# A change to a kernel

A Trainium2 kernel in raw Bass for eight cores. Each change is traced through the code before it is run; then its result is given, and at the end why.

## The inputs

From the reference program:

~~~python
kernel_name = 'mk_seq_postln_d1_jaxref_r4_db0c2b'
~~~

The reference program's inputs, by name, type and shape, before any split over the cores:

~~~text
L0_attn_hidden_states: float32 [2, 2048, 512]
L0_attn_Wq: float32 [512, 512]
L0_attn_bq: float32 [512]
L0_attn_Wk: float32 [256, 512]
L0_attn_bk: float32 [256]
L0_attn_Wv: float32 [256, 512]
L0_attn_bv: float32 [256]
L0_attn_Wo: float32 [512, 512]
L0_attn_bo: float32 [512]
L0_attn_rand_matrix: float32 [16, 32]
L0_ffn_gate_W_packed: int32 [4096, 256]
L0_ffn_gate_scales: float32 [4096, 16]
L0_ffn_up_W_packed: int32 [4096, 256]
L0_ffn_up_scales: float32 [4096, 16]
L0_ffn_down_W_packed: int32 [512, 2048]
L0_ffn_down_scales: float32 [512, 128]
~~~

## The kernel

This version passes the check below. Parts that the changes do not touch are left out, as marked.

~~~python
from contextlib import ExitStack
import concourse.bass as bass
from concourse import mybir
ALU = mybir.AluOpType
ACT = mybir.ActivationFunctionType
AX = mybir.AxisListType
F32 = mybir.dt.float32
F16 = mybir.dt.float16
I32 = mybir.dt.int32
U16 = mybir.dt.uint16
U8 = mybir.dt.uint8
F8 = mybir.dt.float8e5
P = 128
CORES = 8
HID = 512
HEADS = 16
KV_HEADS = 8
GROUP = HEADS // KV_HEADS
D = HID // HEADS
E = D // 2
BATCH = 2
SEQ = 2048
TOKENS = BATCH * SEQ
MLP = 4096
TB = TOKENS // CORES
QUARTERS = SEQ // TB
TT = TB // P
KT = HID // P
KVW = KV_HEADS * D
QKV = HID + 2 * KVW
HALF_HEADS = HEADS // 2
HALF_ROWS = TB // 2
QK_JOBS = (KVW + HID) // P
JOBS_OF = (range(0, 4), range(4, 6))
NORM_HEADS = KV_HEADS + HEADS
FIRST_HEADS = KV_HEADS + HALF_HEADS
UNITS = 2 * TT
CH = 512
CHUNKS = MLP // CH
NT = CH // P
UC = 512
UNIT_KINDS = (("hidden", 0), ("hidden", 1), ("hidden", 2), ("down", 0), ("hidden", 3), ("down", 1))
UPC = len(UNIT_KINDS)
ALL_UNITS = CHUNKS * UPC
UW = 2 * UC
WBUF = UPC * 2 * UW
HALVES = ((0, 0), (0, 1), (1, 0))
W_SCALE = 256.0
X1_SCALE = 1024.0
FFN_SCALE = 256.0
INTER_SCALE = 0.25
G_SCALE = X1_SCALE * FFN_SCALE
FP4_BITS = 2.0 ** 14
LN_EPS = 1e-5
NORM_EPS = 1e-6
TWO_PI = 6.283185307179586
HALF_TURN = 3.1415925
ROUND = 1.5 * 2.0 ** 23
GELU_C = 0.7978845608028654
GELU_A = 0.044715
RSQRT_SEED = float(0x5F3759DF - (2 << 23) - (1 << 31))
WARM_UPS = 10
PAIRS = HALF_HEADS * KV_HEADS
SCORE_SCALE = -2.0 * GROUP / D
SCORE_SHIFT = GROUP * E / D / SCORE_SCALE
O_SCALE = 8.0
ATT_SCALE = SCORE_SCALE / (O_SCALE * W_SCALE)
C_IDENT = 0
C_ONES4 = C_IDENT + P
ONES_AT = FIRST_HEADS - 4
C_SIGN = C_ONES4 + 2 * FIRST_HEADS - 4
C_BIAS = C_SIGN + 1
C_END = C_BIAS + QK_JOBS
S_SUM, S_MEAN, S_SQUARES, S_VAR, S_ROOT, S_STEP, S_DEV, S_VAR64, S_SHIFT, S_EPS, S_END = range(0, 44, 4)
BOTH = ((0, HALF_ROWS), (HALF_ROWS, TB))
HALF_TURNS_FROM = 0
TURNS = ([(0, nt, lo, hi) for lo, hi in BOTH for nt in range(NT)] +
# ... lines 78 to 80 left out
LAST = len(TURNS)
def downs_before(turn):
    return sum((hi - lo) // P for _, _, lo, hi in TURNS[:max(turn, 0)])
def last_turn(chunk, row=None):
    return max(t for t, (c, _, lo, hi) in enumerate(TURNS) if c == chunk and (row is None or lo <= row < hi))
def turn_that_held(turn):
    _, nt, lo, hi = TURNS[turn]
    return max((t for t in range(turn) if TURNS[t][1] == nt and TURNS[t][2] < hi and lo < TURNS[t][3]), default=-1)
def unit_of(chunk, kind, n):
    return chunk * UPC + UNIT_KINDS.index((kind, n))
def units_of_turn(turn):
    return UNIT_PLAN.get(turn, ())
class Own:
    def __init__(self, eng, sem):
        self.eng, self.sem, self.n = eng, sem, 0
    def tick(self, ins):
        ins.then_inc(self.sem, 1)
        self.n += 1
    def wait(self, but=0):
        self.eng.wait_ge(self.sem, self.n - but)
    def done(self, ins):
        self.tick(ins)
        self.wait()
def build(nc, xblk, x_rows, wqkv_d, wo_d, r_d, consts_d, bv_d, bo_d, table_d, codes_d, scales_d, out):
    with ExitStack() as ctx:
        def sb(name, cols, dt=F32):
            return ctx.enter_context(nc.sbuf_tensor(name, [P, cols], dt))
        def sem(name):
            return ctx.enter_context(nc.semaphore(name))
        def carve(t, off, cols, dt=F32):
            size = 2 if t.dtype == F16 else 4
            nbytes = cols * (2 if dt in (F16, U16) else 4)
            v = t[:, off // size:(off + nbytes) // size]
            return v if t.dtype == dt else v.bitcast(dt)
        WCOLS = QKV // 2
        PART = KT * WCOLS
        ZA = sb("zone_a", HALF_HEADS * KV_HEADS * TT * D)
        ZB = sb("zone_b", QK_JOBS * 3 * TB)
        ZC = sb("zone_c", 2 * 2 * PART, F16)
        ZD = sb("zone_d", 4 * HALF_HEADS * KV_HEADS * E)
        W0 = sb("weights_0", WBUF, F16)
        XT = sb("x_transposed", 2 * KT * TB, F16)
        WO = sb("wo_rows", KT * HID)
        XROWS = sb("rows", TT * HID)
        TAB = sb("rotary_table", 2 * TB)
        ANG = sb("angles", 512 + TT * KV_HEADS * E + HALF_HEADS * E)
        V = sb("values", TT * KVW)
        OT = sb("o_transposed", 2 * KT * P)
        CODES = sb("code_ring", 2 * UC, I32)
        SCL = sb("scale_ring", 2 * UC)
        C8 = sb("codes8", 2 * UC, U8)
        BITS = sb("fp4_bits", 2 * UW, U8)
        SIGN = sb("fp4_sign", UW, U8)
# ... lines 134 to 137 left out
        MISC = sb("misc", sum(n for _, n in misc_cols))
# ... lines 139 to 148 left out
        score = part_of["score"].rearrange("p (u n) -> p u n", u=UNITS)
# ... lines 150 to 161 left out
        dif = ZD[:, :].rearrange("p (u n) -> p u n", u=4)
# ... lines 163 to 174 left out
        def heads_of(half):
            return 4 * len(JOBS_OF[half])
        def unit_weights(u, half):
            base = ((u % UPC) * 2 + half) * UW
            return weights[(u // UPC) % 3][:, base:base + UW]
        def hidden_weight(c, m, kt, half, nt):
            base = (kt % 2) * UC + (kt // 2 * 2 + m) * P
            return unit_weights(unit_of(c, "hidden", nt), half)[:, base:base + P]
        def down_weight(c, nt, half):
            return unit_weights(unit_of(c, "down", nt // 2), half)[:, (nt % 2) * UC:(nt % 2 + 1) * UC]
        def two(t, n, cols):
            return t[:, (n % 2) * cols:(n % 2 + 1) * cols]
        def by_nibble(v):
            return v.rearrange("p (n c) -> p n c", n=2)
        bank = [ctx.enter_context(nc.psum_tensor(f"bank{b}", [P, 512], F32))[:, :] for b in range(8)]
# ... lines 190 to 202 left out
        x_hi, x_lo = sem("x_hi"), sem("x_lo")
        wqkv_hi, wqkv_lo = sem("wqkv_hi"), sem("wqkv_lo")
        prepared = sem("prepared")
        job_ready, rotated = sem("job_ready"), sem("rotated")
        value_ready, value_used = sem("value_ready"), sem("value_used")
        squared = sem("squared")
        norm_summed, norm_ready, norm_turned = sem("norm_summed"), sem("norm_ready"), sem("norm_turned")
        norm_used = sem("norm_inverted")
        feat_ready, feat_used = sem("feat_ready"), sem("feat_used")
        dif_ready, dif_ready_pool, dif_used = sem("dif_ready"), sem("dif_ready_pool"), sem("dif_used")
        pool_angles_ready = sem("pool_angles_ready")
        sin_ready, sin2_ready = sem("sin_ready"), sem("sin2_ready")
        score_ready = sem("score_ready")
        prod_ready, prod_ready_pool = sem("prod_ready"), sem("prod_ready_pool")
        sum_ready = sem("sum_ready")
        ot_hi, ot_kept, ot_lo, ot_lo_pool = sem("ot_hi"), sem("ot_kept"), sem("ot_lo"), sem("ot_lo_pool")
        wo_scaled, wo_hi, wo_lo = sem("wo_scaled"), sem("wo_hi"), sem("wo_lo")
        att_ready, x1_ready, tr_ready = sem("att_ready"), sem("x1_ready"), sem("tr_ready")
        x1_hi, x1_lo = sem("x1_hi"), sem("x1_lo")
        c8_ready, w32_ready = sem("c8_ready"), sem("w32_ready")
        weight_hi, weight_lo = sem("weight_hi"), sem("weight_lo")
        gate_ready, up_ready = sem("gate_ready"), sem("up_ready")
        gate_squared, z_ready, tanh_ready = sem("gate_squared"), sem("z_ready"), sem("tanh_ready")
        inter_ready, inter_hi, inter_lo = sem("inter_ready"), sem("inter_hi"), sem("inter_lo")
        down_ready = sem("down_ready")
        mean_ready, spread_ready = sem("mean_ready"), sem("spread_ready")
        deviation_ready, x1_shift_ready = sem("deviation_ready"), sem("x1_shift_ready")
        shift_ready, out_ready, out_shifted = sem("shift_ready"), sem("out_ready"), sem("out_shifted")
        out_written = sem("out_written")
        own_sem, own_dq_sem = sem("vector_own"), sem("vector_own_dequant")
        block = ctx.enter_context(nc.Block())
        def ge(eng, semaphore, value):
            if value > 0:
                eng.wait_ge(semaphore, value)
        def stat_of(base, of_rows):
            return stat[:, base + of_rows.start:base + of_rows.stop]
        def raw_score(u):
            if u in POOL_UNITS:
                return score[:, u, :]
            at = DVE_UNITS.index(u)
            return score_bank[:, at * PAIRS:(at + 1) * PAIRS]
        def product_operands(n):
            rt, tt = divmod(n, TT)
            half, quarter = divmod(rt, 2)
            shape = [P, HALF_HEADS // 2, KV_HEADS, D]
            heads = slice(quarter * (HALF_HEADS // 2), (quarter + 1) * (HALF_HEADS // 2))
            return (prod[half][:, heads, :, tt, :],
                    raw_score(half * TT + tt).rearrange("p (h g) -> p h g", g=KV_HEADS)[:, heads, :].unsqueeze(3)
                    .to_broadcast(shape),
                    val[:, tt, :].rearrange("p (g d) -> p g d", d=D).unsqueeze(1).to_broadcast(shape))
        def difference_operands(u, queries):
            shape = [P, HALF_HEADS, KV_HEADS, E]
            return (dif[:, u % 4, :].rearrange("p (h g e) -> p h g e", h=HALF_HEADS, g=KV_HEADS),
                    queries.rearrange("p (h e) -> p h e", e=E).unsqueeze(2).to_broadcast(shape),
                    key_angles[:, u % TT, :].rearrange("p (g e) -> p g e", e=E).unsqueeze(1).to_broadcast(shape))
        def differences_by_vector(below):
            return below - sum(1 for u in POOL_DIFFERENCES if u < below)
        def products_by(pool, below):
            order = [n for step, n in (POOL_ORDER if pool else VECTOR_ORDER) if step == "product"]
            return max(i + 1 for i, n in enumerate(order) if n < below)
        @block.sync
        def _(sp):
            def load_weights(c, k):
                sp.dma_start(wraw[:, c, k, :], wqkv_d[c, k]).then_inc(wraw_loaded[c][k], 16)
# ... lines 267 to 272 left out
            def load_unit(u):
                ge(sp, c8_ready, u - 1)
                sp.dma_start(two(CODES, u, UC), codes_d[u]).then_inc(codes_loaded[u % 2], 16)
                ge(sp, w32_ready, u - 1)
                sp.dma_start(two(SCL, u, UC), scales_d[u]).then_inc(scales_loaded[u % 2], 16)
            load_unit(0)
# ... lines 279 to 286 left out
            for rt in range(TT):
                if rt == TT - 1:
                    sp.wait_ge(out_ready, 1)
                else:
                    sp.wait_ge(out_shifted, rt + 1)
                sp.dma_start(out[rt * P:(rt + 1) * P, :], rows[:, rt, :]).then_inc(out_written, 16)
            sp.wait_ge(out_written, 16 * TT)
        @block.gpsimd
        def _(pool):
            def x_low(k):
                pool.wait_ge(x_hi, k + 1)
                nc.gpsimd.tensor_tensor(xt[:, 1, k, :], xs[:, k, :], xt[:, 0, k, :], ALU.subtract).then_inc(x_lo, 1)
            def rows_bias(rt):
                if rt == 0:
                    pool.wait_ge(biases_loaded, 16 * 2)
                    pool.wait_ge(rows_loaded, 16)
                nc.gpsimd.tensor_tensor(rows[:, rt, :], rows[:, rt, :], bo, ALU.add).then_inc(rows_biased, 1)
            for k in range(KT):
                x_low(k)
            def product(n):
                rt, tt = divmod(n, TT)
                pool.wait_ge(score_ready, POOL_UNITS.index(rt // 2 * TT + tt) + 1)
                pool.wait_ge(value_used, tt // 2 + 1)
                to, scores, values = product_operands(n)
                nc.gpsimd.tensor_tensor(to, scores, values, ALU.mult).then_inc(prod_ready_pool, 1)
            def difference(u):
                pool.wait_ge(pool_angles_ready, 1)
                to, of_queries, of_keys = difference_operands(u, pool_queries)
                nc.gpsimd.tensor_tensor(to, of_queries, of_keys, ALU.subtract).then_inc(dif_ready_pool, 1)
            def wo_low(_):
                pool.wait_ge(wo_hi, 1)
                nc.gpsimd.tensor_tensor(wo_halves[:, 1], wo, wo_halves[:, 0], ALU.subtract).then_inc(wo_lo, 1)
            def turned_low(rt):
                pool.wait_ge(ot_kept, rt - TT // 2 + 1)
                nc.gpsimd.tensor_tensor(ot[:, rt % 2, 1, :], ot32[:, rt % 2, :], ot[:, rt % 2, 0, :],
                                        ALU.subtract).then_inc(ot_lo_pool, 1)
            steps = {"wo_low": wo_low, "turned_low": turned_low, "rows_bias": rows_bias, "product": product, "dif": difference}
            for step, n in POOL_ORDER:
                steps[step](n)
        @block.scalar
        def _(act):
            def weights_high(c, k):
                act.wait_ge(wraw_loaded[c][k], 16)
                nc.scalar.activation(wqkv[:, c, 0, k, :], wraw[:, c, k, :], ACT.Copy, scale=W_SCALE).then_inc(wqkv_hi, 1)
            def square(k):
                act.wait_ge(job_ready, k + 1)
                nc.scalar.activation(squares[:, k, :], job[k], ACT.Square, bias=biases[:, k:k + 1]).then_inc(squared, 1)
            def root(half):
                act.wait_ge(norm_summed, half + 1)
                count = heads_of(half)
                nc.scalar.activation(roots[0:count, :], norm_bank[0:count, :], ACT.Sqrt).then_inc(norm_ready, 1)
            def sine(u):
                if u in POOL_DIFFERENCES:
                    act.wait_ge(dif_ready_pool, 1)
                else:
                    act.wait_ge(dif_ready, differences_by_vector(u + 1))
                nc.scalar.activation(dif[:, u % 4, :], dif[:, u % 4, :], ACT.Sin, scale=HALF_TURN).then_inc(sin_ready, 1)
                act.wait_ge(sin_ready, u + 1)
                nc.scalar.activation(dif[:, u % 4, :], dif[:, u % 4, :], ACT.Square).then_inc(sin2_ready, 1)
            def rescore(u):
                act.wait_ge(dif_used, u + 1)
                nc.scalar.activation(score[:, u, :], score[:, u, :], ACT.Copy,
                                     bias=SCORE_SHIFT).then_inc(score_ready, 1)
            def wo_split(k):
                if k == 0:
                    act.wait_ge(wo_loaded, 16)
                    act.wait_ge(value_ready, 2)
                    act.wait_ge(job_ready, QK_JOBS)
                nc.scalar.activation(wo[:, k, :], wo[:, k, :], ACT.Copy, scale=W_SCALE).then_inc(wo_scaled, 1)
                act.wait_ge(wo_scaled, k + 1)
                last = nc.scalar.activation(wo_halves[:, 0, k, :], wo[:, k, :], ACT.Copy)
                if k == KT - 1:
                    last.then_inc(wo_hi, 1)
            def turned(rt):
                act.wait_ge(sum_ready, rt + 1)
                ge(act, att_ready, rt - 1)
                nc.scalar.activation(ot[:, rt % 2, 0, :], row_bank[rt], ACT.Copy, scale=O_SCALE).then_inc(ot_hi, 1)
                if rt >= TT // 2:
                    nc.scalar.activation(ot32[:, rt % 2, :], row_bank[rt], ACT.Copy, scale=O_SCALE).then_inc(ot_kept, 1)
            def keep_high(rt):
                act.wait_ge(tr_ready, rt + 1)
                nc.scalar.activation(xt[:, 0, :, rt * P:(rt + 1) * P], row_bank[rt].rearrange("p (k n) -> p k n", k=KT),
                                     ACT.Copy, scale=X1_SCALE).then_inc(x1_hi, 1)
            def narrow(u):
                act.wait_ge(codes_loaded[u % 2], 16 * (u // 2 + 1))
                ge(act, w32_ready, u - 1)
                nc.scalar.activation(two(C8, u, UC),
                                     two(CODES, u, UC).bitcast(U8).rearrange("p (n four) -> p n four", four=4)[:, :, 0],
                                     ACT.Copy).then_inc(c8_ready, 1)
            def weight_high(u):
                act.wait_ge(w32_ready, u + 1)
                chunk = u // UPC
                if u % UPC == 0:
                    if chunk == 1:
                        act.wait_ge(sum_ready, TT // 2)
                    elif chunk == 2:
                        act.wait_ge(sum_ready, TT)
                    elif chunk >= 3:
                        act.wait_ge(down_ready, downs_before(last_turn(chunk - 3) + 1))
                nc.scalar.activation(unit_weights(u, 0), two(W32, u, UW), ACT.Copy).then_inc(weight_hi, 1)
            def gate_square(t):
                _, _, lo, hi = TURNS[t]
                act.wait_ge(gate_ready, t + 1)
                ge(act, inter_ready, t - 1)
                nc.scalar.activation(zbuf[:, t % 2, lo:hi], gate[t % 2][:, lo:hi], ACT.Square,
                                     scale=GELU_A ** 0.5 / G_SCALE).then_inc(gate_squared, 1)
            def tanh(t):
                _, _, lo, hi = TURNS[t]
                act.wait_ge(z_ready, t + 1)
                nc.scalar.activation(zbuf[:, t % 2, lo:hi], zbuf[:, t % 2, lo:hi], ACT.Tanh,
                                     scale=GELU_C / G_SCALE).then_inc(tanh_ready, 1)
            def spread(n):
                norm, rt = divmod(n, TT)
                act.wait_ge(mean_ready, n + 1)
                nc.scalar.activation(row_bank[rt], rows[:, rt, :], ACT.Square, bias=stat[:, S_MEAN + rt:S_MEAN + rt + 1],
                                     accum_out=stat[:, S_SQUARES + rt:S_SQUARES + rt + 1]).then_inc(spread_ready, 1)
            def deviation(of_rows, norm):
                act.wait_ge(spread_ready, norm * TT + of_rows.stop)
                nc.scalar.activation(stat_of(S_DEV, of_rows), stat_of(S_SQUARES, of_rows), ACT.Sqrt,
                                     bias=stat[:, S_EPS:S_EPS + 1], scale=4.0 / HID).then_inc(deviation_ready, 1)
            def standardise_x1(rt):
                act.wait_ge(x1_shift_ready, 1)
                nc.scalar.activation(rows[:, rt, :], rows[:, rt, :], ACT.Identity, bias=stat[:, S_SHIFT + rt:S_SHIFT + rt + 1],
                                     scale=stat[:, S_ROOT + rt:S_ROOT + rt + 1]).then_inc(x1_ready, 1)
            def standardise(rt):
                act.wait_ge(shift_ready, rt // 2 + 1)
                nc.scalar.activation(rows[:, rt, :], rows[:, rt, :], ACT.Identity, bias=stat[:, S_SHIFT + rt:S_SHIFT + rt + 1],
                                     scale=stat[:, S_ROOT + rt:S_ROOT + rt + 1]).then_inc(out_shifted, 1)
            def inter_high(t):
                _, nt, lo, hi = TURNS[t]
                act.wait_ge(inter_ready, t + 1)
                ge(act, down_ready, downs_before(turn_that_held(t) + 1))
                nc.scalar.activation(inter[:, nt, 0, lo:hi], inter32[:, t % 2, lo:hi], ACT.Copy).then_inc(inter_hi, 1)
            for k in range(KT):
                act.wait_ge(x_loaded[k], 16)
                nc.scalar.activation(xt[:, 0, k, :], xs[:, k, :], ACT.Copy).then_inc(x_hi, 1)
                weights_high(0, k)
            steps = {"square": square, "root": root, "sine": sine, "rescore": rescore, "wo_split": wo_split, "turned": turned,
                     "keep_high": keep_high, "narrow": narrow, "whi": weight_high, "spread": spread, "deviation": lambda half: deviation(range(2 * half, 2 * half + 2), 0), "x1": standardise_x1,
                     "weights_high": lambda k: weights_high(1, k), "prepared": lambda _: act.wait_ge(prepared, 2)}
            for step, n in SCALAR_ORDER:
                steps[step](n)
            for t in range(LAST):
                for step, n in SCALAR_EARLY.get(t, ()):
                    steps[step](n)
                units = units_of_turn(t)
                for u in units:
                    narrow(u)
                gate_square(t)
                for u in units_of_turn(t - 1)[-1:]:
                    weight_high(u)
                tanh(t)
                for step, n in SCALAR_BETWEEN.get(t, ()):
                    steps[step](n)
                inter_high(t)
                for u in units[:-1]:
# ... lines 443 to 445 left out
            for rt in (2, 3):
                spread(TT + rt)
                deviation(range(rt, rt + 1), 1)
            standardise(2)
        @block.vector
        def _(dve):
            own = Own(dve, own_sem)
            own_dq = Own(dve, own_dq_sem)
            def weights_low(c, k):
                dve.wait_ge(wqkv_hi, c * KT + k + 1)
                nc.vector.scalar_tensor_tensor(wqkv[:, c, 1, k, :], wraw[:, c, k, :], W_SCALE, wqkv[:, c, 0, k, :],
                                               ALU.mult, ALU.subtract).then_inc(wqkv_lo, 1)
            def prepare(_):
                dve.wait_ge(constants_loaded, 16 * 2)
                nc.vector.tensor_scalar(biases, cst[:, C_BIAS:C_END], W_SCALE, None, ALU.mult).then_inc(prepared, 1)
                nc.vector.tensor_scalar(rdir[:, 4 * E:], rdir[:, 4 * E:], cst[:, C_SIGN:C_SIGN + 1], None,
                                        ALU.mult).then_inc(prepared, 1)
                dve.wait_ge(prepared, 2)
            def rotate(k):
                if k == 0:
                    dve.wait_ge(table_loaded, 16)
                dve.wait_ge(squared, k + 1)
                for c in range(2):
                    last = nc.vector.scalar_tensor_tensor(ring32[k][:, c * TB:(c + 1) * TB], job[k], biases[:, k:k + 1],
                                                          tab[:, c, :], ALU.add, ALU.mult)
                last.then_inc(rotated, 1)
            def value(pair):
                if pair == 0:
                    dve.wait_ge(biases_loaded, 16 * 2)
                dve.wait_ge(value_ready, pair + 1)
                nc.vector.scalar_tensor_tensor(
                    val[:, 2 * pair:2 * pair + 2, :], value_bank[pair].rearrange("p (t n) -> p t n", t=2), 1.0 / W_SCALE,
                    bv.unsqueeze(1).to_broadcast([P, 2, KVW]), ALU.mult, ALU.add).then_inc(value_used, 1)
            def norm_inverse(half):
                dve.wait_ge(norm_turned, half + 1)
                r = norms[half]
                own.done(nc.vector.tensor_scalar(
                    r, norm_bank[:, 0:TT * heads_of(half)].rearrange("p (t n) -> p t n", t=TT),
                    NORM_EPS * W_SCALE, TWO_PI, ALU.max, ALU.mult))
                nc.vector.reciprocal(r, r).then_inc(norm_used, 1)
            def normalise(n):
                half, tiles = (0, slice(2 * n, 2 * n + 2)) if n < 2 else (1, slice(0, TT))
                bank_ = feat[half][n % 2]
                count = tiles.stop - tiles.start
                dve.wait_ge(norm_used, half + 1)
                dve.wait_ge(feat_ready, n + 1)
                mine = ANG[:, 0:512] if half == 0 else bank_
                own.done(nc.vector.tensor_tensor(
                    mine.rearrange("p (t h e) -> p t h e", t=count, e=E),
                    bank_.rearrange("p (t h e) -> p t h e", t=count, e=E),
                    norms[half][:, tiles, :].unsqueeze(3).to_broadcast([P, count, heads_of(half), E]), ALU.mult))
                own.done(nc.vector.tensor_scalar(turns, mine, ROUND, None, ALU.add))
                if half == 0:
                    by_tile = [v.rearrange("p (t n) -> p t n", t=count) for v in (turns, mine, bank_)]
                    keys, queries = slice(0, KV_HEADS * E), slice(KV_HEADS * E, FIRST_HEADS * E)
                    own.tick(nc.vector.scalar_tensor_tensor(
                        key_angles[:, tiles, :], by_tile[0][:, :, keys], ROUND, by_tile[1][:, :, keys],
                        ALU.subtract, ALU.subtract))
                    in_bank = count - sum(1 for tt in POOL_DIFFERENCES if tt in range(tiles.start, tiles.stop))
                    own.tick(nc.vector.scalar_tensor_tensor(
                        by_tile[2][:, :in_bank, queries], by_tile[0][:, :in_bank, queries], ROUND,
                        by_tile[1][:, :in_bank, queries], ALU.subtract, ALU.subtract))
                    if in_bank < count:
                        nc.vector.scalar_tensor_tensor(
                            pool_queries, by_tile[0][:, in_bank, queries], ROUND,
                            by_tile[1][:, in_bank, queries], ALU.subtract, ALU.subtract).then_inc(pool_angles_ready, 1)
                else:
                    own.tick(nc.vector.scalar_tensor_tensor(mine, turns, ROUND, mine, ALU.subtract, ALU.subtract))
                own.wait()
            def difference(u):
                half, tt = divmod(u, TT)
                ge(dve, dif_used, u - 3)
                if half == 0:
                    queries = feat[0][tt // 2].rearrange("p (t n) -> p t n", t=2)[:, tt % 2, KV_HEADS * E:]
                else:
                    queries = feat[1][0].rearrange("p (t n) -> p t n", t=TT)[:, tt, :]
                to, of_queries, of_keys = difference_operands(u, queries)
                nc.vector.tensor_tensor(to, of_queries, of_keys, ALU.subtract).then_inc(dif_ready, 1)
            def scores(u):
                dve.wait_ge(sin2_ready, u + 1)
                if u == DVE_UNITS[0]:
                    dve.wait_ge(value_used, 2)
                nc.vector.tensor_reduce(raw_score(u), dif[:, u % 4, :].rearrange("p (n e) -> p n e", e=E),
                                        AX.X, ALU.add).then_inc(dif_used, 1)
            def product(n):
                rt, tt = divmod(n, TT)
                dve.wait_ge(dif_used, rt // 2 * TT + tt + 1)
                dve.wait_ge(value_used, tt // 2 + 1)
                to, scores, values = product_operands(n)
                nc.vector.scalar_tensor_tensor(to, scores, SCORE_SHIFT, values, ALU.add, ALU.mult).then_inc(prod_ready, 1)
            def mean(of_rows):
                nc.vector.tensor_scalar(stat_of(S_MEAN, of_rows), stat_of(S_SUM, of_rows), -1.0 / HID, None,
                                        ALU.mult).then_inc(mean_ready, len(of_rows))
            def add_to_rows(rt, psum, scale):
                own.tick(nc.vector.scalar_tensor_tensor(rows[:, rt, :], psum, scale, rows[:, rt, :], ALU.mult, ALU.add,
                                                        accum_out=stat[:, S_SUM + rt:S_SUM + rt + 1]))
            def add_attention(rt):
                dve.wait_ge(rows_biased, rt + 1)
                dve.wait_ge(att_ready, rt + 1)
                add_to_rows(rt, row_bank[rt], ATT_SCALE)
                own.wait()
                mean(range(rt, rt + 1))
            def newton_seed(of_rows, norm):
                squares_, y, t, v4 = [stat_of(base, of_rows) for base in (S_SQUARES, S_ROOT, S_STEP, S_VAR)]
                dve.wait_ge(spread_ready, norm * TT + of_rows.stop)
                own.done(nc.vector.tensor_scalar(v4, squares_, 4.0 / HID, 4.0 * LN_EPS, ALU.mult, ALU.add))
                own.tick(nc.vector.tensor_scalar(t.bitcast(I32), v4.bitcast(I32), 1, None, ALU.logical_shift_right))
                own.tick(nc.vector.tensor_scalar(stat_of(S_DEV, of_rows), squares_, 16.0 / HID, 16.0 * LN_EPS, ALU.mult, ALU.add))
                own.wait(but=1)
                own.tick(nc.vector.tensor_scalar(y.bitcast(I32), t.bitcast(I32), -1.0, RSQRT_SEED, ALU.mult, ALU.add))
                own.tick(nc.vector.tensor_scalar(stat_of(S_VAR64, of_rows), squares_, 64.0 / HID, 64.0 * LN_EPS, ALU.mult, ALU.add))
            def newton_step(of_rows, v):
                own.wait()
                for rt in of_rows:
                    y, t = stat[:, S_ROOT + rt:S_ROOT + rt + 1], stat[:, S_STEP + rt:S_STEP + rt + 1]
                    own.tick(nc.vector.tensor_scalar(t, y, y, stat[:, v + rt:v + rt + 1], ALU.mult, ALU.mult))
                for rt in of_rows:
                    y, t = stat[:, S_ROOT + rt:S_ROOT + rt + 1], stat[:, S_STEP + rt:S_STEP + rt + 1]
                    own.wait(but=len(of_rows) - 1)
                    own.tick(nc.vector.scalar_tensor_tensor(y, t, -3.0, y, ALU.add, ALU.mult))
            def inverse_root(of_rows, norm):
                newton_seed(of_rows, norm)
                for v in (S_VAR64, S_DEV, S_VAR):
                    newton_step(of_rows, v)
            def variance(of_rows, norm):
                dve.wait_ge(spread_ready, norm * TT + of_rows.stop)
                own.tick(nc.vector.tensor_scalar(stat_of(S_VAR, of_rows), stat_of(S_SQUARES, of_rows), -4.0 / HID, -4.0 * LN_EPS,
                                                 ALU.mult, ALU.add))
            def refined_root(of_rows, deviations):
                y, t, v4, dev = [stat_of(base, of_rows) for base in (S_ROOT, S_STEP, S_VAR, S_DEV)]
                dve.wait_ge(deviation_ready, deviations)
                own.done(nc.vector.reciprocal(y, dev))
                if len(of_rows) == 1:
                    own.done(nc.vector.tensor_scalar(t, y, y, v4, ALU.mult, ALU.mult))
                else:
                    own.done(nc.vector.tensor_tensor(t, y, y, ALU.mult))
                    own.done(nc.vector.tensor_tensor(t, t, v4, ALU.mult))
                own.done(nc.vector.scalar_tensor_tensor(y, t, 3.0, y, ALU.add, ALU.mult))
            def shift(of_rows):
                return nc.vector.tensor_tensor(stat_of(S_SHIFT, of_rows), stat_of(S_MEAN, of_rows), stat_of(S_ROOT, of_rows),
                                               ALU.mult)
            def standardise(rt):
                return nc.vector.tensor_scalar(rows[:, rt, :], rows[:, rt, :], stat[:, S_MEAN + rt:S_MEAN + rt + 1],
                                               stat[:, S_ROOT + rt:S_ROOT + rt + 1], ALU.add, ALU.mult)
            def first_norm(half):
                of_rows = range(2 * half, 2 * half + 2)
                if half == 0:
                    refined_root(of_rows, 1)
                    shift(of_rows).then_inc(x1_shift_ready, 1)
                else:
                    inverse_root(of_rows, 0)
                    own.wait()
                    for rt in of_rows:
                        standardise(rt).then_inc(x1_ready, 1)
            def add_ffn(of_rows):
                for rt in of_rows:
                    t = last_turn(CHUNKS - 1, rt * P)
                    dve.wait_ge(down_ready, downs_before(t) + rt - TURNS[t][2] // P + 1)
                    add_to_rows(rt, down[rt], 1.0 / (INTER_SCALE * FFN_SCALE))
                own.wait()
                mean(of_rows)
            def last_rows():
                add_ffn(range(2, 3))
                add_ffn(range(3, 4))
                variance(range(2, 3), 1)
                refined_root(range(2, 3), 2)
                shift(range(2, 3)).then_inc(shift_ready, 1)
                variance(range(3, 4), 1)
                refined_root(range(3, 4), 3)
                standardise(3).then_inc(out_ready, 1)
            def turned_low(rt):
                dve.wait_ge(ot_hi, rt + 1)
                nc.vector.scalar_tensor_tensor(ot[:, rt % 2, 1, :], row_bank[rt], O_SCALE, ot[:, rt % 2, 0, :],
                                               ALU.mult, ALU.subtract).then_inc(ot_lo, 1)
            def keep_low(rt):
                dve.wait_ge(x1_hi, rt + 1)
                nc.vector.scalar_tensor_tensor(
                    xt[:, 1, :, rt * P:(rt + 1) * P], row_bank[rt].rearrange("p (k n) -> p k n", k=KT), X1_SCALE,
                    xt[:, 0, :, rt * P:(rt + 1) * P], ALU.mult, ALU.subtract).then_inc(x1_lo, 1)
# ... lines 625 to 640 left out
            def rescale(u):
                own_dq.wait()
                dve.wait_ge(scales_loaded[u % 2], 16 * (u // 2 + 1))
                ge(dve, weight_lo, u - 1)
                nc.vector.scalar_tensor_tensor(
                    by_nibble(two(W32, u, UW)), by_nibble(two(BITS, u, UW).bitcast(F8)), FP4_BITS * FFN_SCALE,
                    two(SCL, u, UC).unsqueeze(1).to_broadcast([P, 2, UC]), ALU.mult, ALU.mult).then_inc(w32_ready, 1)
            def dequantise(u):
                decode(u)
                rescale(u)
            def weight_low(u):
                dve.wait_ge(weight_hi, u + 1)
                nc.vector.tensor_tensor(unit_weights(u, 1), two(W32, u, UW), unit_weights(u, 0),
                                        ALU.subtract).then_inc(weight_lo, 1)
            def inter_low(t):
                _, nt, lo, hi = TURNS[t]
                dve.wait_ge(inter_hi, t + 1)
                nc.vector.tensor_tensor(inter[:, nt, 1, lo:hi], inter32[:, t % 2, lo:hi], inter[:, nt, 0, lo:hi],
                                        ALU.subtract).then_inc(inter_lo, 1)
# ... lines 660 to 670 left out
            for t in range(LAST):
# ... lines 672 to 677 left out
                nc.vector.scalar_tensor_tensor(zbuf[:, b, lo:hi], zbuf[:, b, lo:hi], 1.0, gate[b][:, lo:hi],
                                               ALU.add, ALU.mult).then_inc(z_ready, 1)
                for step, n in VECTOR_BETWEEN.get(t, ()):
                    steps[step](n)
# ... lines 682 to 704 left out
        def _(pe):
            def warm_up(_):
                pe.wait_ge(zeroed, 1)
                for _ in range(WARM_UPS):
                    nc.tensor.matmul(bank[7], warm[:, 0:P], warm, start=True, stop=True)
# ... lines 710 to 747 left out
            def sum_squares(half):
                if half == 1:
                    pe.wait_ge(norm_used, 1)
                for s in JOBS_OF[half]:
                    pe.wait_ge(squared, s + 1)
                    at = C_ONES4 + ONES_AT - 4 * (s - JOBS_OF[half].start)
                    last = nc.tensor.matmul(norm_bank[0:heads_of(half), :], cst[:, at:at + heads_of(half)],
                                            squares[:, s, :], start=s == JOBS_OF[half].start,
                                            stop=s == JOBS_OF[half].stop - 1)
                last.then_inc(norm_summed, 1)
            def turn_norms(half):
                pe.wait_ge(norm_ready, half + 1)
                count = heads_of(half)
                for tt in range(TT):
                    last = nc.tensor.transpose(norm_bank[:, tt * count:(tt + 1) * count],
                                               roots[0:count, tt * P:(tt + 1) * P], ident[0:count, 0:count])
                last.then_inc(norm_turned, 1)
# ... lines 765 to 782 left out
            def sum_heads(rt):
# ... lines 784 to 788 left out
                if rt == 3:
                    pe.wait_ge(dif_ready, differences_by_vector(UNITS))
                ge(pe, prod_ready, products_by(False, (rt + 1) * TT))
                ge(pe, prod_ready_pool, products_by(True, (rt + 1) * TT))
# ... lines 793 to 813 left out
            def turn_x1(rt):
                pe.wait_ge(x1_ready, rt + 1)
                for kt in range(KT):
                    lo = (kt // 2) * 2 * P + kt % 2
                    last = nc.tensor.transpose(row_bank[rt][:, kt * P:(kt + 1) * P], rows[:, rt, lo:lo + 2 * P - 1:2], ident)
                last.then_inc(tr_ready, 1)
            def hidden(ps, m, t):
                c, nt, lo, hi = TURNS[t]
                for kt in range(KT):
                    for a, h in HALVES:
                        last = nc.tensor.matmul(ps[:, lo:hi], hidden_weight(c, m, kt, a, nt), xt[:, h, kt, lo:hi],
                                                start=(kt == 0 and a + h == 0), stop=(kt == KT - 1 and a == 1))
                return last
            def down_product(t):
                c, nt, lo, hi = TURNS[t]
                pe.wait_ge(weight_lo, unit_of(c, "down", nt // 2) + 1)
                pe.wait_ge(inter_lo, t + 1)
                for rt in range(lo // P, hi // P):
                    for a, h in HALVES:
                        last = nc.tensor.matmul(down[rt], inter[:, nt, a, rt * P:(rt + 1) * P], down_weight(c, nt, h),
                                                start=(c == 0 and nt == 0 and a + h == 0),
                                                stop=(c == CHUNKS - 1 and nt == NT - 1 and a == 1))
                    last.then_inc(down_ready, 1)
            steps = {"warm": warm_up, "heads": project_heads, "values": project_values, "norms": sum_squares, "turn_norms": turn_norms,
                     "directions": directions, "sum": sum_heads, "project_o": project_o, "turn_x1": turn_x1}
            for step, n in TENSOR_ORDER:
                steps[step](n)
            for t in range(LAST):
                for step, n in TENSOR_EARLY.get(t, ()):
                    steps[step](n)
                c, nt, lo, hi = TURNS[t]
                pe.wait_ge(weight_lo, unit_of(c, "hidden", nt) + 1)
                if nt == 0:
                    pe.wait_ge(x1_lo, hi // P)
                if t == 0:
                    pe.wait_ge(dif_ready, differences_by_vector(UNITS))
                if t == 1:
                    ge(pe, prod_ready, products_by(False, 4 * TT))
                ge(pe, inter_ready, t - 1)
                hidden(gate[t % 2], 0, t).then_inc(gate_ready, 1)
                hidden(up[t % 2], 1, t).then_inc(up_ready, 1)
                for step, n in TENSOR_BETWEEN.get(t, ()):
                    steps[step](n)
                if t >= 2:
                    down_product(t - 2)
            down_product(LAST - 2)
            down_product(LAST - 1)
POOL_TILES = (0, 1)
POOL_UNITS = tuple(u for u in range(UNITS) if u % TT in POOL_TILES)
DVE_UNITS = tuple(u for u in range(UNITS) if u % TT not in POOL_TILES)
POOL_DIFFERENCES = (3,)
POOL_ORDER = [("dif", 3), ("product", 0), ("product", 1), ("product", 4), ("product", 5), ("rows_bias", 0), ("rows_bias", 1),
              ("rows_bias", 2), ("rows_bias", 3), ("wo_low", 0), ("product", 8), ("product", 9), ("product", 12), ("product", 13), ("turned_low", 2), ("turned_low", 3)]
SCALAR_ORDER = ([("prepared", 0), ("narrow", 0), ("square", 0), ("square", 1), ("square", 2), ("square", 3),
                 ("root", 0)] + [("weights_high", k) for k in range(KT)] +
                [("whi", 0), ("sine", 0), ("sine", 1), ("sine", 2), ("rescore", 0), ("sine", 3), ("rescore", 1),
                 ("square", 4), ("square", 5), ("narrow", 1), ("root", 1)] + [("wo_split", k) for k in range(KT)] + [("sine", 4),
                 ("sine", 5), ("rescore", 4), ("turned", 0), ("sine", 6), ("rescore", 5), ("sine", 7),
                 ("turned", 1), ("narrow", 2), ("spread", 0), ("spread", 1), ("deviation", 0), ("x1", 0), ("x1", 1), ("whi", 1), ("turned", 2),
                 ("narrow", 3), ("whi", 2), ("keep_high", 0), ("keep_high", 1), ("narrow", 4), ("whi", 3),
                 ("turned", 3), ("whi", 4), ("spread", 2)])
SCALAR_EARLY = {0: [("spread", 3)]}
SCALAR_BETWEEN = {2: [("keep_high", 2), ("keep_high", 3)], LAST - 2: [("spread", 4), ("spread", 5)]}
VECTOR_ORDER = ([("weights_low_0", k) for k in range(KT)] + [("prepare", 0), ("dq", 0)] +
                [("rotate", k) for k in range(4)] + [("weights_low_1", k) for k in range(KT)] +
                [("norm_inverse", 0), ("norm", 0), ("dif", 0), ("dif", 1), ("norm", 1), ("dif", 2), ("value", 0),
                 ("scores", 0), ("scores", 1), ("value", 1), ("scores", 2), ("product", 2),
                 ("rotate", 4), ("rotate", 5), ("scores", 3), ("product", 3),
                 ("product", 6), ("product", 7), ("norm_inverse", 1),
                 ("norm", 2), ("dif", 4), ("dif", 5), ("dif", 6), ("dif", 7), ("scores", 4), ("scores", 5),
                 ("turned_low", 0), ("scores", 6), ("product", 10), ("scores", 7), ("turned_low", 1), ("product", 11), ("product", 14),
                 ("product", 15), ("add", 0), ("add", 1), ("variance", 0), ("wlo", 0), ("ln", 0), ("dq", 1), ("dq", 2),
                 ("wlo", 1), ("keep_low", 0), ("keep_low", 1), ("dq", 3), ("wlo", 2), ("dq", 4), ("wlo", 3), ("add", 2),
                 ("wlo", 4), ("add", 3)])
VECTOR_EARLY = {1: [("ln", 1)], 3: [("keep_low", 2), ("keep_low", 3)], LAST - 2: [("add_ffn", 0)], LAST - 1: [("seed", 0)],
                LAST: [("step", S_VAR), ("shift", 0), ("last_rows", 0)]}
VECTOR_BETWEEN = {LAST - 1: [("step", S_VAR64)]}
VECTOR_LATE = {LAST - 1: [("step", S_DEV)]}
TENSOR_ORDER = ([("warm", 0), ("heads", 0), ("norms", 0), ("directions", 0), ("turn_norms", 0), ("directions", 1),
                 ("directions", 2), ("directions", 3), ("values", 0), ("values", 1), ("heads", 1), ("norms", 1),
                 ("directions", 4), ("turn_norms", 1), ("sum", 0), ("sum", 1), ("project_o", 0), ("project_o", 1),
                 ("sum", 2), ("turn_x1", 0), ("turn_x1", 1), ("sum", 3), ("project_o", 2), ("project_o", 3)])
TENSOR_EARLY = {}
TENSOR_BETWEEN = {2: [("turn_x1", 2), ("turn_x1", 3)]}
FIRST_UNITS = 5
UNIT_PLAN = {}
for _turn in range(LAST):
    _next = FIRST_UNITS + sum(len(v) for v in UNIT_PLAN.values())
    _count = 2 if _turn >= 2 * NT and _turn % 2 == 0 else 0 if _turn in (1, 2) else 1
    UNIT_PLAN[_turn] = tuple(range(_next, min(_next + _count, ALL_UNITS)))
ROW_SHAPE = (BATCH, TT, HEADS // TT, QUARTERS, SEQ // HEADS // QUARTERS, HID)
def by_token(a):
    n = a.shape[-1]
    return a.reshape(-1, TB // 16, 4, TT, n).transpose(0, 3, 2, 1, 4).reshape(-1, TB, n)
def host_constants():
    import numpy as np
    c = np.zeros((P, C_END), np.float32)
    c[:, C_IDENT:C_IDENT + P] = np.eye(P, dtype=np.float32)
# ... lines 912 to 914 left out
    inv = np.float32(1.0) / np.power(np.float32(10000.0), np.arange(0, D, 2, dtype=np.float32) / np.float32(D))
    freqs = np.arange(SEQ, dtype=np.float32)[:, None] * inv.astype(np.float32)[None, :]
    emb = by_token(np.concatenate([freqs, freqs], axis=-1).astype(np.float64))
    tab = np.stack([np.cos(emb), np.sin(emb)]).astype(np.float32)
    tab = np.tile(tab.transpose(1, 3, 0, 2), (1, 4, 1, 1)).reshape(QUARTERS, P, 2 * TB)
    return c, tab
def kernel(**inputs):
# ... lines 922 to 929 left out
    rt = a["attn_rand_matrix"].T
# ... lines 931 to 963 left out
    args = [nc.dram_tensor(k, in_maps[0][k].shape, mybir.dt.from_np(in_maps[0][k].dtype), kind="ExternalInput").ap()
            for k in names]
    out = nc.dram_tensor("out", (TB, HID), F32, kind="ExternalOutput").ap()
# ... lines 967 to 972 left out
~~~

## The check

Each version is built for the chip and then run in the instruction-level simulator with its race detector on. The run must end, and the outputs must be finite and agree with the reference within bounds. A version can fail by a data race, a semaphore race, a deadlock, NaN or inf, wrong values, a read of memory that it has not written, or a refusal by the build. The simulator fills memory that was never written with NaN and refuses most reads of bytes that still belong to an earlier tile.

## Change 1, to the kernel above

~~~diff
--- before.py
+++ after.py
@@ -209,7 +209,8 @@
         norm_summed, norm_ready, norm_turned = sem("norm_summed"), sem("norm_ready"), sem("norm_turned")
         norm_used = sem("norm_inverted")
         feat_ready, feat_used = sem("feat_ready"), sem("feat_used")
-        dif_ready, dif_ready_pool, dif_used = sem("dif_ready"), sem("dif_ready_pool"), sem("dif_used")
+        dif_ready, dif_ready_pool = sem("dif_ready"), sem("dif_ready_pool")
+        dif_used, dif_used_pool = sem("dif_used"), sem("dif_used_pool")
         pool_angles_ready = sem("pool_angles_ready")
         sin_ready, sin2_ready = sem("sin_ready"), sem("sin2_ready")
         score_ready = sem("score_ready")
@@ -229,6 +230,7 @@
         deviation_ready, x1_shift_ready = sem("deviation_ready"), sem("x1_shift_ready")
         shift_ready, out_ready, out_shifted = sem("shift_ready"), sem("out_ready"), sem("out_shifted")
         out_written = sem("out_written")
+        pool_scores_sem = sem("pool_own_scores")
         own_sem, own_dq_sem = sem("vector_own"), sem("vector_own_dequant")
         block = ctx.enter_context(nc.Block())
         def ge(eng, semaphore, value):
@@ -236,6 +238,11 @@
                 eng.wait_ge(semaphore, value)
         def stat_of(base, of_rows):
             return stat[:, base + of_rows.start:base + of_rows.stop]
+        def wait_scores(eng, u):
+            if u in POOL_UNITS:
+                eng.wait_ge(dif_used_pool, POOL_UNITS.index(u) + 1)
+            else:
+                eng.wait_ge(dif_used, DVE_UNITS.index(u) + 1)
         def raw_score(u):
             if u in POOL_UNITS:
                 return score[:, u, :]
@@ -303,6 +310,17 @@
                 nc.gpsimd.tensor_tensor(rows[:, rt, :], rows[:, rt, :], bo, ALU.add).then_inc(rows_biased, 1)
             for k in range(KT):
                 x_low(k)
+            own_scores = Own(pool, pool_scores_sem)
+            def scores(u):
+                pool.wait_ge(sin2_ready, u + 1)
+                terms, span = dif[:, u % 4, :].rearrange("p (n e) -> p n e", e=E), E // 2
+                while span > 1:
+                    own_scores.done(nc.gpsimd.tensor_tensor(terms[:, :, 0:span], terms[:, :, 0:span], terms[:, :, span:2 * span],
+                                                            ALU.add))
+                    span //= 2
+                nc.gpsimd.tensor_tensor(score[:, u, :], terms[:, :, 0], terms[:, :, 1], ALU.add).then_inc(dif_used_pool, 1)
+                pool.wait_ge(dif_used_pool, POOL_UNITS.index(u) + 1)
+                nc.gpsimd.tensor_scalar(score[:, u, :], score[:, u, :], SCORE_SHIFT, None, ALU.add).then_inc(score_ready, 1)
             def product(n):
                 rt, tt = divmod(n, TT)
                 pool.wait_ge(score_ready, POOL_UNITS.index(rt // 2 * TT + tt) + 1)
@@ -320,7 +338,7 @@
                 pool.wait_ge(ot_kept, rt - TT // 2 + 1)
                 nc.gpsimd.tensor_tensor(ot[:, rt % 2, 1, :], ot32[:, rt % 2, :], ot[:, rt % 2, 0, :],
                                         ALU.subtract).then_inc(ot_lo_pool, 1)
-            steps = {"wo_low": wo_low, "turned_low": turned_low, "rows_bias": rows_bias, "product": product, "dif": difference}
+            steps = {"wo_low": wo_low, "turned_low": turned_low, "rows_bias": rows_bias, "scores": scores, "product": product, "dif": difference}
             for step, n in POOL_ORDER:
                 steps[step](n)
         @block.scalar
@@ -343,10 +361,6 @@
                 nc.scalar.activation(dif[:, u % 4, :], dif[:, u % 4, :], ACT.Sin, scale=HALF_TURN).then_inc(sin_ready, 1)
                 act.wait_ge(sin_ready, u + 1)
                 nc.scalar.activation(dif[:, u % 4, :], dif[:, u % 4, :], ACT.Square).then_inc(sin2_ready, 1)
-            def rescore(u):
-                act.wait_ge(dif_used, u + 1)
-                nc.scalar.activation(score[:, u, :], score[:, u, :], ACT.Copy,
-                                     bias=SCORE_SHIFT).then_inc(score_ready, 1)
             def wo_split(k):
                 if k == 0:
                     act.wait_ge(wo_loaded, 16)
@@ -421,7 +435,7 @@
                 act.wait_ge(x_loaded[k], 16)
                 nc.scalar.activation(xt[:, 0, k, :], xs[:, k, :], ACT.Copy).then_inc(x_hi, 1)
                 weights_high(0, k)
-            steps = {"square": square, "root": root, "sine": sine, "rescore": rescore, "wo_split": wo_split, "turned": turned,
+            steps = {"square": square, "root": root, "sine": sine, "wo_split": wo_split, "turned": turned,
                      "keep_high": keep_high, "narrow": narrow, "whi": weight_high, "spread": spread, "deviation": lambda half: deviation(range(2 * half, 2 * half + 2), 0), "x1": standardise_x1,
                      "weights_high": lambda k: weights_high(1, k), "prepared": lambda _: act.wait_ge(prepared, 2)}
             for step, n in SCALAR_ORDER:
@@ -514,7 +528,8 @@
                 own.wait()
             def difference(u):
                 half, tt = divmod(u, TT)
-                ge(dve, dif_used, u - 3)
+                if u >= 4:
+                    wait_scores(dve, u - 4)
                 if half == 0:
                     queries = feat[0][tt // 2].rearrange("p (t n) -> p t n", t=2)[:, tt % 2, KV_HEADS * E:]
                 else:
@@ -529,7 +544,7 @@
                                         AX.X, ALU.add).then_inc(dif_used, 1)
             def product(n):
                 rt, tt = divmod(n, TT)
-                dve.wait_ge(dif_used, rt // 2 * TT + tt + 1)
+                wait_scores(dve, rt // 2 * TT + tt)
                 dve.wait_ge(value_used, tt // 2 + 1)
                 to, scores, values = product_operands(n)
                 nc.vector.scalar_tensor_tensor(to, scores, SCORE_SHIFT, values, ALU.add, ALU.mult).then_inc(prod_ready, 1)
@@ -862,29 +877,28 @@
 POOL_UNITS = tuple(u for u in range(UNITS) if u % TT in POOL_TILES)
 DVE_UNITS = tuple(u for u in range(UNITS) if u % TT not in POOL_TILES)
 POOL_DIFFERENCES = (3,)
-POOL_ORDER = [("dif", 3), ("product", 0), ("product", 1), ("product", 4), ("product", 5), ("rows_bias", 0), ("rows_bias", 1),
-              ("rows_bias", 2), ("rows_bias", 3), ("wo_low", 0), ("product", 8), ("product", 9), ("product", 12), ("product", 13), ("turned_low", 2), ("turned_low", 3)]
+POOL_ORDER = [("dif", 3), ("scores", 0), ("product", 0), ("scores", 1), ("product", 1), ("product", 4), ("product", 5), ("rows_bias", 0), ("rows_bias", 1),
+              ("rows_bias", 2), ("rows_bias", 3), ("wo_low", 0), ("scores", 4), ("product", 8), ("scores", 5), ("product", 9), ("product", 12), ("product", 13), ("turned_low", 2), ("turned_low", 3)]
 SCALAR_ORDER = ([("prepared", 0), ("narrow", 0), ("square", 0), ("square", 1), ("square", 2), ("square", 3),
                  ("root", 0)] + [("weights_high", k) for k in range(KT)] +
-                [("whi", 0), ("sine", 0), ("sine", 1), ("sine", 2), ("rescore", 0), ("sine", 3), ("rescore", 1),
+                [("whi", 0), ("sine", 0), ("sine", 1), ("sine", 2), ("sine", 3),
                  ("square", 4), ("square", 5), ("narrow", 1), ("root", 1)] + [("wo_split", k) for k in range(KT)] + [("sine", 4),
-                 ("sine", 5), ("rescore", 4), ("turned", 0), ("sine", 6), ("rescore", 5), ("sine", 7),
-                 ("turned", 1), ("narrow", 2), ("spread", 0), ("spread", 1), ("deviation", 0), ("x1", 0), ("x1", 1), ("whi", 1), ("turned", 2),
-                 ("narrow", 3), ("whi", 2), ("keep_high", 0), ("keep_high", 1), ("narrow", 4), ("whi", 3),
-                 ("turned", 3), ("whi", 4), ("spread", 2)])
+                 ("sine", 5), ("turned", 0), ("sine", 6), ("sine", 7),
+                 ("turned", 1), ("narrow", 2), ("spread", 0), ("spread", 1), ("deviation", 0), ("x1", 0), ("x1", 1), ("whi", 1),
+                 ("turned", 2), ("keep_high", 0), ("keep_high", 1), ("narrow", 3), ("whi", 2), ("turned", 3), ("narrow", 4),
+                 ("whi", 3), ("spread", 2)])
 SCALAR_EARLY = {0: [("spread", 3)]}
 SCALAR_BETWEEN = {2: [("keep_high", 2), ("keep_high", 3)], LAST - 2: [("spread", 4), ("spread", 5)]}
 VECTOR_ORDER = ([("weights_low_0", k) for k in range(KT)] + [("prepare", 0), ("dq", 0)] +
                 [("rotate", k) for k in range(4)] + [("weights_low_1", k) for k in range(KT)] +
                 [("norm_inverse", 0), ("norm", 0), ("dif", 0), ("dif", 1), ("norm", 1), ("dif", 2), ("value", 0),
-                 ("scores", 0), ("scores", 1), ("value", 1), ("scores", 2), ("product", 2),
+                 ("value", 1), ("scores", 2), ("product", 2),
                  ("rotate", 4), ("rotate", 5), ("scores", 3), ("product", 3),
                  ("product", 6), ("product", 7), ("norm_inverse", 1),
-                 ("norm", 2), ("dif", 4), ("dif", 5), ("dif", 6), ("dif", 7), ("scores", 4), ("scores", 5),
+                 ("norm", 2), ("dif", 4), ("dif", 5), ("dif", 6), ("dif", 7),
                  ("turned_low", 0), ("scores", 6), ("product", 10), ("scores", 7), ("turned_low", 1), ("product", 11), ("product", 14),
-                 ("product", 15), ("add", 0), ("add", 1), ("variance", 0), ("wlo", 0), ("ln", 0), ("dq", 1), ("dq", 2),
-                 ("wlo", 1), ("keep_low", 0), ("keep_low", 1), ("dq", 3), ("wlo", 2), ("dq", 4), ("wlo", 3), ("add", 2),
-                 ("wlo", 4), ("add", 3)])
+                 ("product", 15), ("add", 0), ("add", 1), ("wlo", 0), ("variance", 0), ("ln", 0), ("dq", 1), ("dq", 2),
+                 ("wlo", 1), ("keep_low", 0), ("keep_low", 1), ("dq", 3), ("wlo", 2), ("add", 2), ("wlo", 3), ("add", 3)])
 VECTOR_EARLY = {1: [("ln", 1)], 3: [("keep_low", 2), ("keep_low", 3)], LAST - 2: [("add_ffn", 0)], LAST - 1: [("seed", 0)],
                 LAST: [("step", S_VAR), ("shift", 0), ("last_rows", 0)]}
 VECTOR_BETWEEN = {LAST - 1: [("step", S_VAR64)]}
@@ -895,11 +909,11 @@
                  ("sum", 2), ("turn_x1", 0), ("turn_x1", 1), ("sum", 3), ("project_o", 2), ("project_o", 3)])
 TENSOR_EARLY = {}
 TENSOR_BETWEEN = {2: [("turn_x1", 2), ("turn_x1", 3)]}
-FIRST_UNITS = 5
+FIRST_UNITS = 4
 UNIT_PLAN = {}
 for _turn in range(LAST):
     _next = FIRST_UNITS + sum(len(v) for v in UNIT_PLAN.values())
-    _count = 2 if _turn >= 2 * NT and _turn % 2 == 0 else 0 if _turn in (1, 2) else 1
+    _count = 2 if _turn >= 2 * NT and _turn % 2 == 0 else 0 if _turn == 1 else 1
     UNIT_PLAN[_turn] = tuple(range(_next, min(_next + _count, ALL_UNITS)))
 ROW_SHAPE = (BATCH, TT, HEADS // TT, QUARTERS, SEQ // HEADS // QUARTERS, HID)
 def by_token(a):
~~~

### Trace

1. The hunks in order.
   - The semaphores `dif_used_pool` and `pool_own_scores` are added.
   - `wait_scores` picks the semaphore by unit.
   - Pool gains `scores(u)`, which touches `dif[:, u % 4, :]` in `ZD` and `score[:, u, :]`.
   - ACT loses `rescore`.
   - Vector `difference` and `product` use `wait_scores`.
   - `POOL_ORDER` gains scores 0, 1, 4, 5, and `VECTOR_ORDER` loses them.
   - `SCALAR_ORDER` loses the rescores and ("whi", 4), and reorders the rest.
   - `VECTOR_ORDER` loses ("dq", 4) and ("wlo", 4).
   - `FIRST_UNITS` goes from 5 to 4, and the zero count in `UNIT_PLAN` is now at turn 1 only. This touches `CODES`, `C8`, `SCL`, `W32` and the weight buffers.

2. Does the Pool tree sum correctly? E = 16, and `terms` is [P, 64, 16]. Span 8 adds 8:16 onto 0:8, span 4 adds 4:8 onto 0:4, span 2 adds 2:4 onto 0:2, and the last add puts columns 0 and 1 into `score[:, u, :]`, 64 wide = `PAIRS`. All sixteen terms are counted once. The operands are fp32 in SBUF, so GpSimd may touch them.

3. Are the Pool steps ordered with each other? The Trainium skill's GPSIMD page says consecutive Pool instructions are no barrier between cores. Each tree step goes through `own_scores.done`, which increments and waits. The last add is followed by `pool.wait_ge(dif_used_pool, POOL_UNITS.index(u) + 1)`, and `product` waits on `score_ready`. With `POOL_UNITS` = (0, 1, 4, 5), the values are 1 to 4 for both. This closes.

4. Is a `dif` slot overwritten too early? `difference(4)` waits `dif_used_pool` >= 1 (unit 0), `difference(5)` >= 2, `difference(6)` waits `dif_used` >= 1 (unit 2), and `difference(7)` >= 2 (unit 3). ACT `sine(4)` then waits `dif_ready` >= 4 (vector differences 0, 1, 2, 4), so it follows Pool's last read of slot 0. Closed by `wait_scores(dve, u - 4)`.

5. Do vector products read the right unit? Product 2 needs unit 2, so `dif_used` >= 1. Product 7 needs unit 3, so 2. Product 10 needs unit 6, so 3. Product 15 needs unit 7, so 4. The vector scores run in the order 2, 3, 6, 7, giving exactly 1 to 4.

6. Can the new Pool order deadlock? `scores(0)` needs `sin2_ready` 1, from `sine(0)` after vector dif 0. ACT `sine(3)` needs Pool dif 3, which comes before `scores(0)`. `wo_low` needs ACT's `wo_split`, which comes before `sine(4)`; Pool `scores(4)` follows `wo_low`. Vector dif 4 needs only Pool scores 0. No cycle appears. Any wait on `dif_used` in the partly omitted PE functions cannot be judged.

7. Does Pool `product(0)` still follow earlier users of its target? Its `scores(0)` waits on `sine(0)`, which is after all of `weights_high` on ACT and after vector dif 0, itself after `weights_low_1`. The removed ACT wait gave nothing more there.

8. Now the units. The plan is worked by hand: at turn 0, `_next` = 4 + 0 = 4 and `_count` = 1, so `UNIT_PLAN[0]` = (4,). Turn 1 has none, and turn 2 gives (5,). The up-front vector list is dq 0, 1, 2, 3 and wlo 0, 1, 2, 3. The up-front ACT list has whi 0, 1, 2, 3. These three match `FIRST_UNITS = 4`.

9. Does the narrow list match too? The new `SCALAR_ORDER` has ("narrow", 0), 1, 2, 3 and still `("turned", 3), ("narrow", 4), ("whi", 3)`. The ACT loop then runs `for u in units: narrow(u)` at turn 0 with units (4,). So `narrow(4)` is issued twice. In the old code the list ended at narrow 4 with the plan starting at 5, so each unit was narrowed once. Is the first call perhaps only a prefetch that the loop skips? The loop has no such test, so both run.

10. What does the first `narrow(4)` release? It is the fifth increment of `c8_ready`, giving 5. In `load_unit(6)`, `ge(sp, c8_ready, u - 1)` asks for 5 and then DMAs `codes_d[6]` into `two(CODES, 6, UC)`, slot 0. The second `narrow(4)` reads `two(CODES, 4, UC)`, also slot 0. Its waits are `codes_loaded[0]` >= 48, already met by units 0, 2, 4, and `w32_ready` >= 3. Neither orders it with the unit 6 DMA. Between the two calls ACT runs whi 3, spread 2 and spread 3, so the DMA has time to be in flight or landed. This is an unordered write and read of `CODES` slot 0.

11. Is something else on SP holding load 6 back? It follows load 5, whose last wait is `w32_ready` >= 4, met by dq 3. `weight_high(3)`, after the first narrow(4), waits for the same `w32_ready` 4. Nothing printed makes SP wait for the second narrow. The remaining load loop is in omitted lines, but `load_unit` itself carries the protection.

12. What of `C8`? The second call writes `C8` slot 0, which the turn's decode of unit 4 reads. Decode is omitted, but a count of 5 for unit 4 would be satisfied by the first call, so that count alone does not order the rewrite with that read. If unit 6 codes had landed, the rewrite would hold the wrong unit.

13. Later counts: after the second call `c8_ready` is 6 before `narrow(5)` has run. `load_unit(7)` asks for 6 and overwrites `CODES` slot 1, which still holds unit 5's codes. It follows the unit 6 scale wait, `w32_ready` >= 5, only; `narrow(5)` at turn 2 needs `w32_ready` >= 4, so these are also unordered. The off-by-one persists through every later unit, so wrong weights would follow as well.

14. Weighing: the score move to Pool is guarded throughout. The duplicated `narrow(4)` leaves the codes ring with a DMA write against an ACT read that no wait orders, met around turn 0 before any output exists. Wrong values would come later, and no cycle stops the run before that. The forecast is a data race on the code ring.

Verdict before the run: it fails with a data race (chance of passing: 4 in 100).

### Result

The version failed with a data race.

~~~text
RaceCondition: Single-core race (core 0)
READ(code_ring) without proper synchronization with prior op WRITE(code_ring) that updates codes_loaded_0 to 64, but this READ only waited on codes_loaded_0 >= 48. The prior op is SDMA packets on HWDGE queue of SP (qSPDynamicHW) engines 0,1,2,3,4,5,6,7,8,9,10,11,12,13,14,15 (#31 on engine 0).
Prior Instruction I-92 :  SP DMACopy wait:S[c8_ready]>=5 out=[dt.int32@code_ring_set:[[1024, 128], [1, 512]]] in=[dt.int32@codes_set+393216:[[512, 128], [1, 512]]] queue=qSPDynamicHW mode=Copy oob_is_err=True cce_op=AluOpType.bypass single_packet=False ant_dge_precooked=True  update:S[codes_loaded_0]+=16
Current Instruction I-499 : ACT Activation wait:S[w32_ready]>=3 out=[dt.uint8@codes8_set:[[1024, 128], [1, 512]]] in=[dt.uint8@code_ring_set:[[4096, 128], [4, 512]], 0, 1, 0] func=ActivationFunctionType.Copy  update:S[c8_ready]++1
~~~

## Trying a fix

Steps 9 and 10 found this fault: I-499 is the second `narrow(4)`, waiting for 48 and `w32_ready` >= 3. I-92 is the unit 6 load, released at `c8_ready` >= 5, raising `codes_loaded_0` to 64. `SCALAR_ORDER` must drop ("narrow", 4), since `FIRST_UNITS = 4` leaves it to turn 0.

~~~diff
--- before.py
+++ after.py
@@ -886,5 +886,5 @@
                  ("sine", 5), ("turned", 0), ("sine", 6), ("sine", 7),
                  ("turned", 1), ("narrow", 2), ("spread", 0), ("spread", 1), ("deviation", 0), ("x1", 0), ("x1", 1), ("whi", 1),
-                 ("turned", 2), ("keep_high", 0), ("keep_high", 1), ("narrow", 3), ("whi", 2), ("turned", 3), ("narrow", 4),
+                 ("turned", 2), ("keep_high", 0), ("keep_high", 1), ("narrow", 3), ("whi", 2), ("turned", 3),
                  ("whi", 3), ("spread", 2)])
 SCALAR_EARLY = {0: [("spread", 3)]}
~~~

Each unit is now narrowed once, so `c8_ready` reaches 5 only with turn 0's `narrow(4)`, and the unit 6 load follows that read. `weight_high(4)` comes at turn 1 and PE first needs `weight_lo` 5 at turn 3, so no cycle appears. From turn 3 on the plan equals the old one. The remaining risk is a left-out load, decode or PE line that depends on the old order or on the old `dif_used` totals, which is likely small. Chance of passing: 86 in 100.

The patched version passed the check.

The pass confirms that one `narrow` per unit closes the race on the code ring, and that no second fault showed in the simulator; the patched version was not run on a chip. The patch cures the fault and gives up neither part of the change nor overlap: the deleted call was surplus work. The printed dq, whi and wlo lists already stop at unit 3, so no other place needs mending. The risk named for left-out lines did not appear.

## Why change 1 failed

The deciding rule is from the code: the ring's release count, `ge(sp, c8_ready, u - 1)`, assumes one `narrow` per unit. The Trainium skill's DMA page adds that data has landed only at the full 16 increments, so a wait for three loads does not cover a fourth. Before the change the hand-written narrow list ended at unit 4 and `UNIT_PLAN` began at unit 5.

A chip would be harmed: ACT may narrow codes of unit 6, or a mix, as unit 4; whether `decode` then reads those codes rests on left-out lines. The surplus increment also releases every later slot one unit early.

The trace in hindsight. The forecast of the trace was right, and steps 9 and 10 decided it.

Step 8 holds: the dq, wlo and whi lists printed after the change each run over units 0 to 3 and match `FIRST_UNITS = 4`.

Step 12 rested on the left-out `decode`, and step 6 left PE waits on `dif_used` open; the patched version, which keeps the score move, settles the latter in the simulator. The later faults of step 13 come from the same extra increment and are gone from the patched version; their effect on values was not run.

To carry over. When a constant that splits units between a hand-written order list and a generated plan changes, check that every per-unit step (narrow, dq, whi, wlo) runs once per unit, because a repeated `narrow` both rereads its ring slot and releases the next load early.
